# A change to a kernel

A Trainium2 kernel in raw Bass. Each change is traced through the code before it is run; then its result is given, and at the end why.

## The inputs

From the reference program:

~~~python
kernel_name = 'mk_xattn_seq_d2_seqx_r4_a7b5fe'
~~~

The reference program's inputs, by name, type and shape:

~~~text
x: float32 [16, 128, 512]
ctx_2048: float32 [16, 128, 512]
mask_1x1xSxS2_fc1: float32 [1, 1, 128, 128]
mask_Bx1xSxS2_ff1: float32 [16, 1, 128, 128]
mask_BxS2_bf1: bool [16, 128]
L0_xattn_ln1_s: float32 [512]
L0_xattn_ln1_b: float32 [512]
L0_xattn_w_qkv: float32 [512, 1536]
L0_xattn_b_qkv: float32 [1536]
L0_xattn_w_ao: float32 [512, 512]
L0_xattn_b_ao: float32 [512]
L0_xattn_ln2_s: float32 [512]
L0_xattn_ln2_b: float32 [512]
L0_xattn_w_q: float32 [512, 512]
L0_xattn_b_q: float32 [512]
L0_xattn_w_kv: float32 [512, 1024]
L0_xattn_b_kv: float32 [1024]
L0_xattn_w_co: float32 [512, 512]
L0_xattn_b_co: float32 [512]
L0_xattn_ln3_s: float32 [512]
L0_xattn_ln3_b: float32 [512]
L0_xattn_w1: float32 [512, 2048]
L0_xattn_b1: float32 [2048]
L0_xattn_w2: float32 [2048, 512]
L0_xattn_b2: float32 [512]
L1_xattn_Wq: float32 [512, 512]
L1_xattn_Wk: float32 [512, 512]
L1_xattn_Wv: float32 [512, 512]
L1_xattn_Wo: float32 [512, 512]
L1_xattn_ln_gamma: float32 [512]
L1_xattn_ln_beta: float32 [512]
L1_xattn_gate: float32 [1]
~~~

## The kernel

This version passes the check below. Parts that the changes do not touch are left out, as marked.

~~~python
from collections import namedtuple
from contextlib import ExitStack
import concourse.bass as bass
from concourse import mybir
NB, T, H = 16, 128, 512
NH, HD = 16, 32
KC = H // 128
GB = 2
GT = GB * T
NG = NB // GB
FF = 4 * H
NPAIR = FF // 256
# ... lines 13 to 17 left out
A, B, D = 0, 1, 2
# ... lines 19 to 27 left out
HALVES = ([("q", 0), ("q", 1), ("k", 0), ("k", 1), ("v", 0), ("v", 1)],
# ... lines 29 to 35 stand in the diff
    return ln_fill(2, q, (q + 1) % 2)
def raw_fill(phase, q, buf):
    return Fill(None, phase, q, buf, 8 * (phase == D) + q)
def attention_steps(phase):
    steps = []
    for b in range(NB):
        odd, q = b % 2, b // 2
        fill, units = None, [None] * 3
# ... lines 44 to 59 left out
        if b < 12 or (phase == A and b < 14):
            units = [(phase, q + 1, 3 * odd + i) for i in range(3)]
        elif phase == A:
# ... lines 63 to 74 stand in the diff
    _next = STEPS[_p][1:] + (STEPS[B][:1] if _p == A else [])
    STEPS[_p] = [s._replace(ahead=n.fill) for s, n in zip(STEPS[_p], _next)] + STEPS[_p][len(_next):]
FILLS = ([ln_fill(0, 0, 0), ln_fill(0, 1, 1)] + [s.fill for p in (A, B) for s in STEPS[p] if s.fill]
         + [mlp_fill(q) for q in range(1, NG)] + [ln_fill(3, 0, 1), raw_fill(D, 0, 0), ln_fill(3, 1, 1)]
# ... lines 79 to 85 stand in the diff
        NB: [(14, 0), (14, 1), (14, 2), (14, 3)]}
# ... lines 87 to 93 left out
STAGED = [[] for _ in range(STG)]
# ... lines 95 to 123 left out
    return PLACE[phase, q, n] % 2 if (phase, q, n) in PLACE else n % 2
# ... lines 125 to 131 stand in the diff
def build(nc, x, enc, mask_a, mask_b, mask_d, weights, columns, rows, gate, ident_in, out):
# ... lines 133 to 135 left out
    with ExitStack() as ctx:
        def sb(name, shape, dt=f32):
            return ctx.enter_context(nc.sbuf_tensor(name, shape, dt))
        def sem(name):
            return ctx.enter_context(nc.semaphore(name))
# ... lines 141 to 145 left out
        chi = sb("context_hi", [128, 2, 512], f32r)
        clo = sb("context_lo", [128, 2, 512], f32r)
        qT = sb("qT", [128, 2, KC, GT])
# ... lines 149 to 155 stand in the diff
        mbias = sb("mask_bias", [128, 2, T])
# ... lines 157 to 165 left out
        total = sb("total", [128, 2, NH])
        rtotal = sb("rtotal", [128, 2, NH])
        rsumT = sb("row_sums_transposed", [NH, T])
        ctxn = sb("context", [128, 512])
        gatec = sb("gate", [128, 2])
        ps = ctx.enter_context(nc.psum_tensor("psum", [128, 8, 512], f32))
        S_BANK, F_BANK, T_BANK, U_BANK = 0, 2, 4, 6
        spread = nc.dram_tensor("row_sums_spread", (4, KC * T), f32, kind="Internal").ap()
# ... lines 174 to 185 left out
        s_rst = sem("row_sums_stored")
        s_rsp = sem("row_sums_spread")
        s_scores = sem("scores")
        s_half = sem("half_unit_projected")
        s_tr = sem("prob_transposed")
        s_r = sem("row_sums_transposed")
        s_pv = sem("prob_times_v")
# ... lines 193 to 196 left out
        s_w2 = sem("w2_applied")
# ... lines 198 to 200 left out
        s_exp = sem("exps")
        s_pta = sem("probT_by_act")
        s_rc = sem("row_sums_out")
        s_chi = sem("ctx_hi")
        s_qk = sem("qk_out")
        s_va = sem("v_out_by_act")
# ... lines 207 to 211 left out
        s_th = sem("tanh")
# ... lines 213 to 219 left out
        s_mb2 = sem("mask_bias_inf")
# ... lines 221 to 226 stand in the diff
        s_v = sem("v_out")
        s_x = sem("stream_updated")
        s_in = sem("tanh_argument")
        s_gy = sem("gelu_twice")
        s_ghi = sem("gelu_hi")
        s_glo = sem("gelu_lo")
# ... lines 233 to 239 left out
        heads = lambda v: v.rearrange("p (h n) -> p h n", n=T)
# ... lines 241 to 243 left out
        slot_of = lambda unit: unit % SLOTS
# ... lines 245 to 251 stand in the diff
            return F_BANK if fill in STEP_FILLS else T_BANK
# ... lines 253 to 258 left out
        def sp_program():
# ... lines 260 to 279 left out
            def load_residual(slot, n, stream, row):
                if n > 0:
                    sp.wait_ge(s_store[slot], 16 * n)
                sp.dma_start(res[:, slot, :], xs[stream][bass.ds(row * T, T), :]).then_inc(s_res[slot], 16)
            def store_residual(slot, count, stream, row):
                sp.wait_ge(s_x, count)
                sp.dma_start(xs[stream][bass.ds(row * T, T), :], res[:, slot, :]).then_inc(s_store[slot], 16)
# ... lines 287 to 295 left out
            def store_row_sums(g):
                sp.wait_ge(s_rc, g + 1)
                if g:
                    sp.wait_ge(s_rsp, 64 * g)
                sp.dma_start(spread.rearrange("j (c n) -> (j c) n", c=KC), rsumT[:, :]).then_inc(s_rst, 16)
            def spread_row_sums(g):
                sp.wait_ge(s_rst, 16 * (g + 1))
                if g:
# ... lines 304 to 330 stand in the diff
            for c in range(KC):
# ... lines 332 to 344 left out
            for st in STEPS[A]:
                step(st)
                if st.b == 13:
                    sp.wait_ge(s_v, 16)
# ... lines 349 to 360 stand in the diff
                load_chunk((13, c))
# ... lines 362 to 383 left out
            load_mask(D, 0)
# ... lines 385 to 390 stand in the diff
            def half_out(phase, q, n):
                name, half = HALVES[phase][n]
                if name != "v":
                    pe.wait_ge(s_qk, qk_count(phase, q, n))
                elif phase == D:
                    pe.wait_ge(s_va, 2 * q + half + 1)
                else:
                    pe.wait_ge(s_v, 16 * phase + 2 * q + half + 1)
            def project(phase, q, n, bank, parts=(0, 1)):
# ... lines 400 to 435 left out
                if 1 in parts:
                    mm.then_inc(s_half, 1)
            def scores(g, before):
                phase, q, half, gp = g // 16, (g % 16) // 2, g % 2, (g // 2) % 2
# ... lines 440 to 447 stand in the diff
                    pe.wait_ge(s_x, 48)
# ... lines 449 to 455 left out
            def fill_out(fill):
                if fill.ln is None:
                    pe.wait_ge(s_rlo, 2 * fill.n + 2)
                else:
# ... lines 460 to 466 stand in the diff
                    else:
# ... lines 468 to 473 stand in the diff
                mm.then_inc(s_tr, 1)
# ... lines 475 to 506 stand in the diff
                elif fill in STEP_FILLS:
                    pe.wait_ge(s_masked, 2 * before + 2)
# ... lines 509 to 516 stand in the diff
                    else:
# ... lines 518 to 552 left out
            def w2(p):
# ... lines 554 to 559 left out
                for t in range(GB):
                    acc = 2 * (1 - g % 2) + t
# ... lines 562 to 570 stand in the diff
                        tok = slice(GT * e + T * t, GT * e + T * t + T)
# ... lines 572 to 585 left out
            def step(i, st):
                phase, b = st.phase, st.b
# ... lines 588 to 638 stand in the diff
                    row_sums(g - 1)
# ... lines 640 to 713 stand in the diff
                    pe.transpose(ps[:, U_BANK + 1, 128 * (k % 4):128 * (k % 4) + 128], ident[:, :], ident[:, :])
# ... lines 715 to 750 left out
            for phase in (A, B):
                for i, st in enumerate(STEPS[phase]):
                    if phase == A and i == 0:
                        half_out(A, 0, 2)
                        half_out(A, 0, 3)
# ... lines 756 to 763 stand in the diff
                w1_bank_free(p)
# ... lines 765 to 791 left out
        def act_program():
            def split(chunk):
                unit, c = chunk
                slot = slot_of(unit)
                buf, n = STAGE_OF[chunk]
                act.wait_ge(s_raw[buf], 16 * n)
                if c == 0 or unit in (12, 13, 14):
                    slot_free(unit)
                act.activation(whi[:, slot, c, :], raw[:, buf, :], ACT.Copy).then_inc(s_whi, 1)
# ... lines 801 to 831 left out
            def v_out(q, n):
                half = HALVES[D][n][1]
# ... lines 834 to 840 stand in the diff
                    qk_out(phase, q, n)
                elif phase == D:
# ... lines 843 to 853 stand in the diff
                act.wait_ge(s_max, 2 * g + quarter // 2 + 1)
# ... lines 855 to 861 left out
            def row_sums_out(g):
                act.wait_ge(s_r, g + 1)
                if g:
                    act.wait_ge(s_rst, 16 * g)
# ... lines 866 to 877 stand in the diff
                act.wait_ge(s_ft, 2 * fill.n + 2)
# ... lines 879 to 902 left out
            def tanh(p):
                act.wait_ge(s_in, p + 1)
                act.activation(hw(p), hw(p), ACT.Tanh, scale=GELU_A * GELU_C).then_inc(s_th, 1)
            def hidden_out(p):
# ... lines 907 to 920 left out
                if p >= 4:
# ... lines 922 to 962 stand in the diff
                    split(st.weight)
# ... lines 964 to 969 stand in the diff
                    prob_out(g - 1, 0)
                    hidden_out(2 * b - 28)
# ... lines 972 to 1020 stand in the diff
            act.wait_ge(s_power, 1)
# ... lines 1022 to 1051 left out
            last_steps_of_b()
# ... lines 1053 to 1059 stand in the diff
                hidden_out(p)
# ... lines 1061 to 1082 left out
        def dve_program():
            def split(chunk):
                unit, c = chunk
                slot = slot_of(unit)
                buf, n = STAGE_OF[chunk]
                dve.wait_ge(s_whi, HI_COUNT[chunk])
                dve.tensor_tensor(wlo[:, slot, c, :], raw[:, buf, :], whi[:, slot, c, :].bitcast(f32),
                                  ALU.subtract).then_inc(s_wlod, 1)
# ... lines 1091 to 1134 left out
            def make_mask_bias(g):
# ... lines 1136 to 1140 left out
                if phase == D:
# ... lines 1142 to 1146 left out
                    dve.tensor_scalar(mbias[:, par, :], mbias[:, par, :], 4.0, None, ALU.mult).then_inc(s_mb2, 1)
            def mask_scores(g, h):
                phase, b, par = g // 16, g % 16, g % 2
# ... lines 1150 to 1156 stand in the diff
                for c in (2 * h, 2 * h + 1):
# ... lines 1158 to 1171 left out
            def inverse_sums(g):
                par = g % 2
                dve.wait_ge(s_exp, 4 * g + 4)
                if g >= 2:
                    dve.wait_ge(s_r, g - 1)
                dve.reciprocal(rtotal[:, par, :].rearrange("p (j c) -> p c j", c=KC),
# ... lines 1178 to 1197 stand in the diff
                    return
                bank = U_BANK + unit_bank(phase, q, n)
# ... lines 1200 to 1206 stand in the diff
                                  ALU.add).then_inc(s_v, 1)
            def stream(g):
# ... lines 1209 to 1214 left out
                else:
                    dve.wait_ge(s_resb, g + 1)
                    dve.tensor_tensor(res[:, par, :], ps[:, U_BANK + 1, :], res[:, par, :], ALU.add).then_inc(s_x, 1)
            def gelu_hi(p):
# ... lines 1219 to 1228 stand in the diff
            def gelu_lo(p):
                dve.wait_ge(s_ghi, p + 1)
                dve.scalar_tensor_tensor(clo[:, gelu_buffer(p), :], hw(p), 0.5, chi[:, gelu_buffer(p), :].bitcast(f32),
                                         ALU.mult, ALU.subtract).then_inc(s_glo, 1)
            def tanh_argument(p):
                dve.wait_ge(s_sq, p + 1)
                dve.scalar_tensor_tensor(hw(p), hw(p), 1.0 / GELU_A, hx(p), ALU.add, ALU.mult).then_inc(s_in, 1)
            def mlp_out(g):
                for t in range(GB):
# ... lines 1238 to 1356 stand in the diff
# ... lines 1357 to 1408 left out
            for phase in (A, B):
                for st in STEPS[phase]:
                    if phase == A or st.b < 14:
# ... lines 1412 to 1420 stand in the diff
# ... lines 1421 to 1453 left out
        def pool_program():
            def split(chunk):
                unit, c = chunk
                slot = slot_of(unit)
                buf, n = STAGE_OF[chunk]
                pool.wait_ge(s_whi, HI_COUNT[chunk])
                pool.tensor_tensor(wlo[:, slot, c, :], raw[:, buf, :], whi[:, slot, c, :].bitcast(f32),
                                   ALU.subtract).then_inc(s_wlo, 1)
# ... lines 1462 to 1476 left out
            def add_mask_bias(g):
                phase, par = g // 16, g % 2
                mb = mbias[:, par if phase == B else 0, :]
                for h in range(2):
# ... lines 1481 to 1484 left out
                    pool.tensor_tensor(half, half, mb.unsqueeze(1).to_broadcast([128, 8, T]), ALU.add).then_inc(s_biased, 1)
            def residual_bias(slot, loads, name):
                pool.wait_ge(s_res[slot], 16 * loads)
# ... lines 1488 to 1502 stand in the diff
# ... lines 1503 to 1505 left out
# ... lines 1506 to 1518 stand in the diff
# ... lines 1519 to 1571 left out
def kernel(x, ctx_2048, mask_1x1xSxS2_fc1, mask_Bx1xSxS2_ff1, mask_BxS2_bf1, **p):
# ... lines 1573 to 1596 left out
    args = [nc.dram_tensor(k, v.shape, mybir.dt.from_np(v.dtype), kind="ExternalInput").ap() for k, v in arrays.items()]
# ... lines 1598 to 1601 left out
~~~

## The check

Each version is built for the chip and then run in the instruction-level simulator with its race detector on. The run must end, and the outputs must be finite and agree with the reference within bounds. A version can fail by a data race, a semaphore race, a deadlock, NaN or inf, wrong values, a read of memory that it has not written, or a refusal by the build. The simulator fills memory that was never written with NaN and refuses most reads of bytes that still belong to an earlier tile.

## Change 1, to the kernel above

~~~diff
--- before.py
+++ after.py
@@ -29,7 +29,7 @@
           [("k", 0), ("k", 1), ("v", 0), ("v", 1), ("q", 0), ("q", 1)],
           [("k", 0), ("k", 1), ("v", 0), ("v", 1), ("q", 0), ("q", 1)])
 Fill = namedtuple("Fill", "ln phase q buf n")
-Step = namedtuple("Step", "phase b cur prev units fill weight ahead")
+Step = namedtuple("Step", "phase b prev ends units fill weight ahead")
 def ln_fill(ln, q, buf):
     return Fill(ln, (A, B, None, D)[ln], q, buf, 8 * ln + q)
 def mlp_fill(q):
@@ -63,12 +63,12 @@
             units = [(B, 0, 3 * odd + i) for i in range(3)]
         elif b < 14:
             units = [(phase, 7, (0, 4)[odd]), (phase, 7, (1, 5)[odd]), None]
+        elif phase == B:
+            units = [None, (phase, 7, (2, 3)[odd]), None]
         else:
-            units = [None, (phase, 7, (2, 3)[odd]), None]
+            units = [(phase, 7, (2, 3)[odd]), None, None]
         weight = None if phase == D or (phase == B and b >= 14) else (b // 4 + (4, 8)[phase], b % 4)
-        steps.append(Step(phase, b, True, b > 0 or phase == B, units, fill, weight, None))
-    if phase != A:
-        steps.append(Step(phase, NB, False, True, [None] * 3, None, None, None))
+        steps.append(Step(phase, b, b > 0 or phase == B, b > 1 or phase == B, units, fill, weight, None))
     return steps
 STEPS = [attention_steps(p) for p in (A, B, D)]
 for _p in (A, B, D):
@@ -79,7 +79,6 @@
          + [s.fill for s in STEPS[D] if s.fill])
 BEFORE = dict(zip(FILLS[1:], FILLS))
 STEP_FILLS = ({s.fill for p in (A, B, D) for s in STEPS[p] if s.fill} | {ln_fill(3, 1, 1)}) - {FILLS[2]}
-LATE_SUMS = (1, 16, 33)
 CHUNKS = [(u, c) for u in (2, 0, 1, 3) for c in range(KC)]
 CHUNKS += [_s.weight for _s in STEPS[A] + STEPS[B] if _s.weight]
 LATE = {14: [(11, 2), (12, 3), (12, 0), (12, 1)], 15: [(12, 2), (11, 3), (13, 0), (13, 1)],
@@ -125,7 +124,7 @@
 def hidden_bank(p):
     return 0 if p < 4 else p % 2
 def gelu_buffer(p):
-    return 1 if p == 0 else p % 2
+    return 1 if p < 3 else (p + 1) % 2
 LAST_SPLITS = {2: (16, 0), 3: (16, 2), 4: (17, 0), 5: (17, 2), 6: (18, 0), 7: (18, 2)}
 def qk_count(phase, q, n):
     return 32 * phase + 4 * q + (n if phase == A or n < 2 else n - 2) + 1
@@ -149,7 +148,6 @@
         kT = sb("kT", [128, 2, KC, GT])
         vv = sb("v", [128, 2, GB, H])
         prob = sb("prob", [128, 2, NH * T])
-        probT = sb("probT", [128, 2, 512])
         lnx = sb("ln_tile", [128, 2, H])
         res = sb("residual", [128, 2, H])
         msk = sb("mask", [128, 2, T])
@@ -221,6 +219,8 @@
         s_masked = sem("masked")
         s_max = sem("row_max")
         s_rt = sem("row_sum_inverse")
+        s_rq = sem("last_row_sum_inverse")
+        s_scaled = sem("last_rows_scaled")
         s_cx = sem("ctx_normalised")
         s_ptd = sem("probT_by_dve")
         s_clo = sem("ctx_lo")
@@ -245,7 +245,7 @@
         def item(st):
             return 16 * st.phase + st.b
         def row_sum_bank(g):
-            return U_BANK if g in (46, 47) else U_BANK + 1
+            return U_BANK if g in (0, 32) else U_BANK + 1
         def out_bank(g):
             return U_BANK if g == 47 else U_BANK + 1
         def fill_bank(fill):
@@ -304,27 +304,30 @@
                     sp.wait_ge(s_clo, 2 * g)
                 for j in range(4):
                     sp.dma_start(ctxn[32 * j:32 * j + 32, :], spread[j:j + 1, :].to_broadcast([32, KC * T])).then_inc(s_rsp, 16)
+            def load_stream(g):
+                load_residual(g % 2, g // 2 + (8 if g >= 32 else 0), g // 16 + (g >= 32), g % 16)
+            def store_stream(g):
+                store_residual(g % 2, g + 1 + (16 if g >= 32 else 0), g // 16 + 1 + (g >= 32), g % 16)
             def step(st):
-                if st.prev:
-                    g = item(st) - 1
-                    load_residual(g % 2, g // 2 + (8 if g >= 32 else 0), g // 16 + (g >= 32), g % 16)
+                g = item(st)
+                if st.ends and g not in (2, 34):
+                    store_stream(g - 3)
+                if st.ends:
+                    load_stream(g - 2)
                 if st.weight:
                     load_chunk(st.weight)
-                if st.cur and st.phase != A and st.b < NB - 1:
+                if st.phase != A and st.b < NB - 1:
                     load_mask(st.phase, st.b + 1)
-                if st.phase == B and st.b in (14, 15, NB):
+                if st.phase == B and st.b >= 14:
                     load_chunk(LATE[st.b][3])
                 if st.prev:
-                    store_row_sums(item(st) - 1)
-                    spread_row_sums(item(st) - 1)
-                if st.ahead and item(st) > 0:
+                    store_row_sums(g - 1)
+                    spread_row_sums(g - 1)
+                if st.ahead and g > 0:
                     load_tiles(st.ahead)
-                if st.phase == B and st.b in (13, 14, 15):
+                if st.phase == B and st.b >= 13:
                     for chunk in LATE[st.b + 1][:3]:
                         load_chunk(chunk)
-                if st.prev:
-                    g = item(st) - 1
-                    store_residual(g % 2, g + 1 + (16 if g >= 32 else 0), g // 16 + 1 + (g >= 32), g % 16)
             load_tiles(FILLS[0])
             sp.dma_start(ident[:, :], ident_in).then_inc(s_first, 16)
             sp.dma_start(cols[:, :], columns).then_inc(s_first, 16)
@@ -349,12 +352,19 @@
                     sp.dma_start(brow[:, ROW_SLOT["B_v"], :], bias_row("B_v")).then_inc(s_row, 16)
             load_mask(B, 0)
             for st in STEPS[B]:
-                if st.b == NB:
-                    load_tiles(mlp_fill(1))
                 step(st)
-                if st.b == 0:
+                if st.b == 1:
                     sp.wait_ge(s_resb, 16)
                     sp.dma_start(brow[:, ROW_SLOT["B_o"], :], bias_row("B_o")).then_inc(s_row, 16)
+            load_tiles(mlp_fill(1))
+            store_stream(29)
+            load_stream(30)
+            load_chunk(LATE[NB][3])
+            store_row_sums(31)
+            spread_row_sums(31)
+            store_stream(30)
+            load_stream(31)
+            store_stream(31)
             sp.wait_ge(s_v, 32)
             sp.dma_start(brow[:, ROW_SLOT["C_o"], :], bias_row("C_o")).then_inc(s_row, 16)
             for c in (2, 3):
@@ -385,6 +395,13 @@
             load_tiles(STEPS[D][0].fill)
             for st in STEPS[D]:
                 step(st)
+            for g in (45, 46, 47):
+                store_stream(g)
+                if g < 47:
+                    load_stream(g + 1)
+                if g == 45:
+                    store_row_sums(46)
+                    spread_row_sums(46)
             for p in range(2):
                 sp.wait_ge(s_store[p], 16 * 32)
         def pe_program():
@@ -440,8 +457,6 @@
                 pe.wait_ge(s_qk, 32 * phase + 4 * q + 4)
                 if g % 16 or phase == B:
                     pe.wait_ge(s_masked, 2 * g)
-                if g >= 2:
-                    pe.wait_ge(s_cx, 2 * (g - 2) + 2)
                 if before:
                     fill_out(before)
                 if g == 32:
@@ -460,7 +475,10 @@
                     pe.wait_ge(s_y, fill.n + 1)
             def transpose_prob(g, c, before):
                 bank = T_BANK + c % 2
-                pe.wait_ge(s_exp, 4 * g + c + 1)
+                if g == 47:
+                    pe.wait_ge(s_scaled, c + 1)
+                else:
+                    pe.wait_ge(s_exp, 4 * g + c + 1)
                 if c >= 2:
                     if c % 2 == 0:
                         pe.wait_ge(s_pta, 2 * g + 1)
@@ -468,6 +486,8 @@
                         pe.wait_ge(s_ptd, 2 * g + 1)
                 elif before:
                     fill_out(before)
+                else:
+                    pe.wait_ge(s_cx, 2 * (g - 1) + c + 1)
                 for j in range(4):
                     s = T * (4 * c + j)
                     mm = pe.transpose(ps[:, bank, T * j:T * j + T], prob[:, g % 2, s:s + T], ident[:, :])
@@ -475,32 +495,28 @@
             def row_sums(g):
                 pe.wait_ge(s_rt, g + 1)
                 if g in (0, 32):
-                    half_out(g // 16, 1 if g == 0 else 0, 1)
-                elif g not in (46, 47):
-                    pe.wait_ge(s_x, g if g < 32 else g + 16)
+                    half_out(g // 16, 1, 3)
+                elif g in (1, 33):
+                    half_out(g // 16, 1, 4)
+                else:
+                    pe.wait_ge(s_x, g - 1 if g < 32 else g + 15)
                 pe.transpose(ps[0:NH, row_sum_bank(g), 0:T], rtotal[:, g % 2, :], ident[:, :]).then_inc(s_r, 1)
             def row_sums_out(g):
                 pe.wait_ge(s_rc, g + 1)
-            def times_v(g, c):
+            def times_v(g):
                 phase, q, gp, half = g // 16, (g % 16) // 2, (g // 2) % 2, g % 2
-                if c % 2 == 0:
-                    pe.wait_ge(s_pta, 2 * g + c // 2 + 1)
-                else:
-                    pe.wait_ge(s_ptd, 2 * g + c // 2 + 1)
-                if c == 0:
-                    if g % 16 != 15 or phase == A:
-                        pe.wait_ge(s_masked, 2 * (g + 1) + 2)
-                    else:
-                        pe.wait_ge(s_cx, 2 * (g - 1) + 2)
-                    if phase == D:
-                        pe.wait_ge(s_va, 2 * q + half + 1)
-                    else:
-                        pe.wait_ge(s_v, 16 * phase + 2 * q + half + 1)
-                for j in range(4):
-                    o = (4 * c + j) * HD
-                    mm = pe.matmul(ps[32 * j:32 * j + 32, c // 2, T * c:T * c + T], vv[:, gp, half, o:o + HD],
-                                   probT[:, c % 2, T * j:T * j + T], start=True, stop=True)
-                mm.then_inc(s_pv, 1)
+                pe.wait_ge(s_pta, 2 * g + 2)
+                pe.wait_ge(s_ptd, 2 * g + 2)
+                if phase == D:
+                    pe.wait_ge(s_va, 2 * q + half + 1)
+                else:
+                    pe.wait_ge(s_v, 16 * phase + 2 * q + half + 1)
+                for c in range(KC):
+                    for j in range(4):
+                        h = 4 * c + j
+                        mm = pe.matmul(ps[32 * j:32 * j + 32, T_BANK + c // 2, T * c:T * c + T], vv[:, gp, half, h * HD:h * HD + HD],
+                                       prob[:, g % 2, T * h:T * h + T], start=True, stop=True)
+                    mm.then_inc(s_pv, 1)
             def fill_transpose(fill, before):
                 if fill == ln_fill(3, 1, 1):
                     pe.wait_ge(s_x, 32 + 2 * (NG - 1))
@@ -509,8 +525,7 @@
                 elif isinstance(before, Fill):
                     fill_out(before)
                 elif before is not None:
-                    pe.wait_ge(s_pta, 2 * before + 2)
-                    pe.wait_ge(s_ptd, 2 * before + 2)
+                    pe.wait_ge(s_cx, 2 * before + 2)
                 for t in range(GB):
                     if fill.ln is None:
                         pe.wait_ge(s_rawx[t], 16 * (fill.n + 1))
@@ -562,9 +577,7 @@
                     if j == 0:
                         if g == 0:
                             pe.wait_ge(s_masked, 64)
-                        elif g == 1:
-                            pe.wait_ge(s_cx, 64)
-                        else:
+                        elif g > 1:
                             pe.wait_ge(s_x, 32 + 2 * (g - 2) + t + 1)
                     n = 0
                     for e in range(2):
@@ -588,51 +601,44 @@
                 g = item(st)
                 steps = STEPS[phase]
                 was = steps[i - 1] if i else (STEPS[A][-1] if phase == B else None)
-                if st.cur:
-                    if g == 32:
-                        scores(g, ln_fill(3, 1, 1))
-                    else:
-                        scores(g, was.fill if was and was.fill in STEP_FILLS else None)
-                if st.units[0]:
-                    if was and (was.units[2] or was.units[0]):
-                        half_out(*(was.units[2] or was.units[0]))
-                    project(*st.units[0], U_BANK)
+                if st.ends:
+                    times_v(g - 2)
+                if g == 32:
+                    scores(g, ln_fill(3, 1, 1))
+                else:
+                    scores(g, was.fill if was and was.fill in STEP_FILLS else None)
+                if was and (was.units[2] or was.units[0]):
+                    half_out(*(was.units[2] or was.units[0]))
+                project(*st.units[0], U_BANK)
+                if st.prev and not st.ends:
+                    project(*st.units[1], U_BANK + 1)
                 if g == 0:
                     fill_transpose(st.fill, FILLS[1])
                 if st.prev:
-                    if g not in LATE_SUMS:
-                        row_sums(g - 1)
+                    row_sums(g - 1)
                     transpose_prob(g - 1, 0, {1: FILLS[2], 33: raw_fill(D, 0, 0)}.get(g))
-                    transpose_prob(g - 1, 1, None)
-                    if g in LATE_SUMS:
-                        row_sums(g - 1)
+                    transpose_prob(g - 1, 1, {1: FILLS[2], 33: raw_fill(D, 0, 0)}.get(g))
                 if st.fill and g:
                     fill_transpose(st.fill, g)
-                if st.units[1]:
-                    if st.prev:
+                if st.ends or not st.prev:
+                    if st.ends:
                         row_sums_out(g - 1)
-                    project(*st.units[1], U_BANK + 1, (0,))
+                    project(*st.units[1], U_BANK + 1)
                 if st.prev:
-                    times_v(g - 1, 0)
-                    times_v(g - 1, 1)
                     transpose_prob(g - 1, 2, None)
                     transpose_prob(g - 1, 3, None)
-                if st.units[1]:
-                    project(*st.units[1], U_BANK + 1, (1,))
                 if st.units[2]:
                     half_out(*st.units[0])
-                    project(*st.units[2], U_BANK, (0,))
-                if st.prev:
-                    times_v(g - 1, 2)
-                    times_v(g - 1, 3)
-                if st.units[2]:
-                    project(*st.units[2], U_BANK, (1,))
-                if st.prev:
+                    if st.prev and not st.ends:
+                        row_sums_out(g - 1)
+                    project(*st.units[2], U_BANK)
+                if st.ends:
                     half_out(*st.units[1])
-                    project_out(g - 1)
+                    project_out(g - 2)
             def last_steps_of_b():
                 for b in (14, 15):
                     g, unit = 16 + b, (B, 7, b - 12)
+                    times_v(g - 2)
                     scores(g, mlp_fill(0) if b == 14 else None)
                     w1_bank_free(2 * b - 28)
                     w1(2 * b - 28)
@@ -640,74 +646,59 @@
                     transpose_prob(g - 1, 0, None)
                     transpose_prob(g - 1, 1, None)
                     row_sums_out(g - 1)
-                    project(*unit, U_BANK + 1, (0,))
-                    times_v(g - 1, 0)
-                    times_v(g - 1, 1)
+                    project(*unit, U_BANK + 1)
                     transpose_prob(g - 1, 2, None)
                     transpose_prob(g - 1, 3, None)
-                    project(*unit, U_BANK + 1, (1,))
                     w1_bank_free(2 * b - 27)
-                    w1(2 * b - 27, (0,))
-                    times_v(g - 1, 2)
-                    times_v(g - 1, 3)
-                    w1(2 * b - 27, (1,))
+                    w1(2 * b - 27)
                     half_out(*unit)
-                    project_out(g - 1)
+                    project_out(g - 2)
+                times_v(30)
+                w2(0)
                 row_sums(31)
                 transpose_prob(31, 0, None)
                 transpose_prob(31, 1, None)
-                w2(0)
-                times_v(31, 0)
-                times_v(31, 1)
+                row_sums_out(31)
+                project_out(30)
                 transpose_prob(31, 2, None)
                 transpose_prob(31, 3, None)
-                times_v(31, 2)
-                times_v(31, 3)
+                w1_bank_free(4)
+                w1(4)
+                times_v(31)
                 w2(1)
-                row_sums_out(31)
                 project_out(31)
             def last_steps_of_d():
+                times_v(44)
                 scores(46, None)
                 row_sums(45)
                 transpose_prob(45, 0, None)
                 transpose_prob(45, 1, None)
-                row_sums_out(45)
-                project(D, 7, 2, U_BANK + 1, (0,))
-                times_v(45, 0)
-                times_v(45, 1)
+                half_out(D, 7, 4)
+                project(D, 7, 2, U_BANK)
                 transpose_prob(45, 2, None)
                 transpose_prob(45, 3, None)
-                project(D, 7, 2, U_BANK + 1, (1,))
-                times_v(45, 2)
-                times_v(45, 3)
+                half_out(D, 7, 5)
+                row_sums_out(45)
+                project_out(44)
+                times_v(45)
                 scores(47, None)
                 half_out(D, 7, 2)
-                project_out(45)
+                project(D, 7, 3, U_BANK)
                 row_sums(46)
                 transpose_prob(46, 0, None)
                 transpose_prob(46, 1, None)
-                pe.wait_ge(s_x, 62)
-                project(D, 7, 3, U_BANK + 1, (0,))
-                times_v(46, 0)
-                times_v(46, 1)
+                row_sums_out(46)
+                project_out(45)
                 transpose_prob(46, 2, None)
                 transpose_prob(46, 3, None)
-                project(D, 7, 3, U_BANK + 1, (1,))
-                times_v(46, 2)
-                times_v(46, 3)
+                times_v(46)
+                transpose_prob(47, 0, None)
+                transpose_prob(47, 1, None)
                 half_out(D, 7, 3)
                 project_out(46)
-                row_sums_out(46)
-                transpose_prob(47, 0, None)
-                transpose_prob(47, 1, None)
-                times_v(47, 0)
-                times_v(47, 1)
                 transpose_prob(47, 2, None)
-                row_sums(47)
                 transpose_prob(47, 3, None)
-                times_v(47, 2)
-                times_v(47, 3)
-                row_sums_out(47)
+                times_v(47)
                 project_out(47)
             def warm_up(times):
                 for k in range(times):
@@ -756,8 +747,6 @@
                     if phase == A or st.b < 14:
                         step(i, st)
             last_steps_of_b()
-            w1_bank_free(4)
-            w1(4)
             w2(2)
             for p in range(5, NG * NPAIR):
                 g, jp = divmod(p, NPAIR)
@@ -834,7 +823,7 @@
                 bank = U_BANK + unit_bank(D, q, n)
                 turn = 16 + q
                 act.wait_ge(s_half, half_count(D, q, n))
-                act.wait_ge(s_pv, 4 * (2 * (turn - 2) + 2))
+                act.wait_ge(s_pv, 4 * (2 * (turn - 2) + half + 1))
                 act.activation(vv[:, q % 2, half, :], ps[:, bank, :], ACT.Copy).then_inc(s_va, 1)
             def half_out(phase, q, n):
                 if HALVES[phase][n][0] != "v":
@@ -843,11 +832,7 @@
                     v_out(q, n)
             def prob_out(g, c):
                 act.wait_ge(s_tr, 4 * g + c + 1)
-                if c == 0 and g:
-                    act.wait_ge(s_pv, 4 * (g - 1) + 3)
-                elif c:
-                    act.wait_ge(s_pv, 4 * g + 1)
-                act.activation(probT[:, 0, :], ps[:, T_BANK, :], ACT.Copy).then_inc(s_pta, 1)
+                act.activation(prob[:, g % 2, 512 * c:512 * c + 512], ps[:, T_BANK, :], ACT.Copy).then_inc(s_pta, 1)
             def exps(g, quarter, part=None):
                 par = g % 2
                 P = prob[:, par, :]
@@ -866,12 +851,15 @@
                 act.activation(rsumT[:, :], ps[0:NH, row_sum_bank(g), 0:T], ACT.Copy).then_inc(s_rc, 1)
             def context_hi(g, h):
                 half = slice(256 * h, 256 * h + 256)
-                act.wait_ge(s_cx, 2 * g + h + 1)
+                if g == 47:
+                    act.wait_ge(s_pv, 4 * g + 2 * h + 2)
+                else:
+                    act.wait_ge(s_cx, 2 * g + h + 1)
                 if g == 32:
                     act.wait_ge(s_w2, NG * NPAIR)
                 elif g:
                     act.wait_ge(s_o, g)
-                act.activation(chi[:, 0, half], ctxn[:, half], ACT.Copy).then_inc(s_chi, 1)
+                act.activation(chi[:, 0, half], ps[:, T_BANK + h, half] if g == 47 else ctxn[:, half], ACT.Copy).then_inc(s_chi, 1)
             def fill_scale(fill):
                 g0, b0 = COL[LN_NAME[fill.ln] + "_s"], COL[LN_NAME[fill.ln] + "_b"]
                 bank = fill_bank(fill)
@@ -922,41 +910,30 @@
                     act.wait_ge(s_glo, p - 3)
                 act.activation(hw(p), hx(p), ACT.Square).then_inc(s_sq, 1)
             def step(st):
-                phase, b, g = st.phase, st.b, item(st)
-                if st.prev and g not in LATE_SUMS:
+                g = item(st)
+                if st.ends:
+                    context_hi(g - 2, 0)
+                    context_hi(g - 2, 1)
+                half_out(*st.units[0])
+                if st.prev and not st.ends:
+                    half_out(*st.units[1])
+                if st.prev:
                     row_sums_out(g - 1)
-                if st.units[0]:
-                    half_out(*st.units[0])
-                if st.prev:
                     prob_out(g - 1, 0)
-                if g in LATE_SUMS:
-                    row_sums_out(g - 1)
                 if st.fill:
                     fill_out(st.fill)
-                if not st.prev and st.units[1]:
+                if not st.prev:
                     half_out(*st.units[1])
-                if st.cur:
-                    exps(g, 0)
+                exps(g, 0)
+                if st.ends:
+                    half_out(*st.units[1])
                 if st.prev:
                     prob_out(g - 1, 2)
-                elif st.units[2]:
+                exps(g, 1)
+                if st.units[2]:
                     half_out(*st.units[2])
-                if st.cur:
-                    exps(g, 1)
-                if st.prev:
-                    context_hi(g - 1, 0)
-                if st.prev and st.units[1]:
-                    half_out(*st.units[1])
-                if st.cur:
-                    exps(g, 2, 0)
-                if st.prev:
-                    context_hi(g - 1, 1)
-                if st.cur:
-                    exps(g, 2, 1)
-                if st.prev and st.units[2]:
-                    half_out(*st.units[2])
-                if st.cur:
-                    exps(g, 3)
+                exps(g, 2)
+                exps(g, 3)
                 if g == 1:
                     split(STEPS[A][0].weight)
                 if st.weight and g:
@@ -964,6 +941,8 @@
             def last_steps_of_b():
                 for b in (14, 15):
                     g = 16 + b
+                    context_hi(g - 2, 0)
+                    context_hi(g - 2, 1)
                     for chunk in LATE[b][:3]:
                         split(chunk)
                     row_sums_out(g - 1)
@@ -972,49 +951,48 @@
                     exps(g, 0)
                     prob_out(g - 1, 2)
                     exps(g, 1)
-                    context_hi(g - 1, 0)
-                    exps(g, 2, 0)
-                    context_hi(g - 1, 1)
-                    exps(g, 2, 1)
                     hidden_out(2 * b - 27)
+                    exps(g, 2)
                     exps(g, 3)
                     split(LATE[b][3])
                     tanh(b - 14)
+                context_hi(30, 0)
+                context_hi(30, 1)
+                for chunk in LATE[NB][:2]:
+                    split(chunk)
                 row_sums_out(31)
                 prob_out(31, 0)
-                for chunk in LATE[NB][:2]:
-                    split(chunk)
+                tanh(2)
+                split(LATE[NB][2])
                 prob_out(31, 2)
-                for chunk in LATE[NB][2:]:
-                    split(chunk)
-                tanh(2)
+                split(LATE[NB][3])
+                hidden_out(4)
                 context_hi(31, 0)
                 context_hi(31, 1)
             def last_steps_of_d():
+                context_hi(44, 0)
+                context_hi(44, 1)
                 row_sums_out(45)
                 prob_out(45, 0)
                 exps(46, 0)
                 prob_out(45, 2)
                 exps(46, 1)
+                half_out(D, 7, 2)
+                exps(46, 2)
+                exps(46, 3)
                 context_hi(45, 0)
-                v_out(7, 2)
-                exps(46, 2, 0)
                 context_hi(45, 1)
-                exps(46, 2, 1)
-                exps(46, 3)
                 row_sums_out(46)
                 prob_out(46, 0)
                 exps(47, 0)
+                half_out(D, 7, 3)
                 prob_out(46, 2)
                 exps(47, 1)
-                v_out(7, 3)
                 context_hi(46, 0)
-                exps(47, 2, 0)
+                exps(47, 2)
                 context_hi(46, 1)
-                exps(47, 2, 1)
                 exps(47, 3)
                 prob_out(47, 0)
-                row_sums_out(47)
                 prob_out(47, 2)
                 context_hi(47, 0)
                 context_hi(47, 1)
@@ -1053,7 +1031,6 @@
             split((13, 2))
             split((13, 3))
             tanh(3)
-            hidden_out(4)
             for p in range(5, NG * NPAIR):
                 g, jp = divmod(p, NPAIR)
                 tanh(p - 1)
@@ -1150,7 +1127,7 @@
                 P = prob[:, par, :]
                 dve.wait_ge(s_scores, g + 1)
                 if g >= 2:
-                    dve.wait_ge(s_tr, 4 * (g - 2) + 4)
+                    dve.wait_ge(s_pv, 4 * (g - 2) + 4)
                 if phase == D:
                     dve.wait_ge(s_mb2, b + 1)
                 other = msk[:, par if phase == B else 0, :] if phase != D else mbias[:, par, :]
@@ -1178,20 +1155,17 @@
                                total[:, par, :].rearrange("p (c j) -> p c j", j=4)).then_inc(s_rt, 1)
             def prob_out(g, c):
                 dve.wait_ge(s_tr, 4 * g + c + 1)
-                if c == 1 and g:
-                    dve.wait_ge(s_pv, 4 * (g - 1) + 4)
-                elif c == 3:
-                    dve.wait_ge(s_pv, 4 * g + 2)
-                dve.tensor_copy(probT[:, 1, :], ps[:, T_BANK + 1, :]).then_inc(s_ptd, 1)
+                dve.tensor_copy(prob[:, g % 2, 512 * c:512 * c + 512], ps[:, T_BANK + 1, :]).then_inc(s_ptd, 1)
             def context(g, h):
                 half = slice(256 * h, 256 * h + 256)
                 dve.wait_ge(s_pv, 4 * g + 2 * h + 2)
                 dve.wait_ge(s_rsp, 64 * (g + 1))
-                dve.tensor_tensor(ctxn[:, half], ps[:, h, half], ctxn[:, half], ALU.mult).then_inc(s_cx, 1)
+                dve.tensor_tensor(ctxn[:, half], ps[:, T_BANK + h, half], ctxn[:, half], ALU.mult).then_inc(s_cx, 1)
             def context_lo(g, h):
                 half = slice(256 * h, 256 * h + 256)
                 dve.wait_ge(s_chi, 2 * g + h + 1)
-                dve.tensor_tensor(clo[:, 0, half], ctxn[:, half], chi[:, 0, half].bitcast(f32), ALU.subtract).then_inc(s_clo, 1)
+                dve.tensor_tensor(clo[:, 0, half], ps[:, T_BANK + h, half] if g == 47 else ctxn[:, half],
+                                  chi[:, 0, half].bitcast(f32), ALU.subtract).then_inc(s_clo, 1)
             def v_out(phase, q, n):
                 name, half = HALVES[phase][n]
                 if name != "v" or phase == D:
@@ -1200,7 +1174,7 @@
                 turn = 8 * phase + q
                 dve.wait_ge(s_half, half_count(phase, q, n))
                 if turn >= 2:
-                    dve.wait_ge(s_pv, 4 * (2 * (turn - 2) + 2))
+                    dve.wait_ge(s_pv, 4 * (2 * (turn - 2) + half + 1))
                 if phase == B and q == 0:
                     dve.wait_ge(s_row, 16)
                 dve.tensor_tensor(vv[:, q % 2, half, :], ps[:, bank, :], brow[:, ROW_SLOT["AB"[phase] + "_v"], :],
@@ -1219,10 +1193,10 @@
                 dve.wait_ge(s_th, p + 1)
                 dve.scalar_tensor_tensor(hw(p), hw(p), 1.0, hx(p), ALU.add, ALU.mult).then_inc(s_gy, 1)
                 dve.wait_ge(s_gy, p + 1)
-                if p == 1:
-                    dve.wait_ge(s_w2, 1)
-                elif p == 2:
+                if p == 3:
                     dve.wait_ge(s_o, 32)
+                elif p in (1, 2):
+                    dve.wait_ge(s_w2, p)
                 elif p:
                     dve.wait_ge(s_w2, p - 1)
                 dve.tensor_scalar(chi[:, gelu_buffer(p), :], hw(p), 0.5, None, ALU.mult).then_inc(s_ghi, 1)
@@ -1238,119 +1212,128 @@
                     dve.wait_ge(s_w2, NPAIR * (g + 1))
                     dve.wait_ge(s_resb, 32 + 2 * g + t + 1)
                     dve.tensor_tensor(res[:, t, :], ps[:, 2 * (1 - g % 2) + t, :], res[:, t, :], ALU.add).then_inc(s_x, 1)
+            def scale_rows(g, quarter):
+                par = g % 2
+                hs = slice(4 * quarter, 4 * quarter + 4)
+                P = heads(prob[:, par, 512 * quarter:512 * quarter + 512])
+                dve.wait_ge(s_exp, 4 * g + quarter + 1)
+                if quarter == 0:
+                    dve.wait_ge(s_r, g - 1)
+                dve.reciprocal(rtotal[:, par, hs], total[:, par, hs]).then_inc(s_rq, 1)
+                dve.wait_ge(s_rq, quarter + 1)
+                dve.tensor_tensor(P, P, rtotal[:, par, hs].unsqueeze(2).to_broadcast([128, 4, T]), ALU.mult).then_inc(s_scaled, 1)
             def step(st):
                 phase, b, g = st.phase, st.b, item(st)
-                if st.cur:
-                    make_mask_bias(g)
-                    mask_scores(g, 0)
-                if st.prev and g != 1:
+                if st.ends:
+                    context(g - 2, 0)
+                    context(g - 2, 1)
+                make_mask_bias(g)
+                mask_scores(g, 0)
+                mask_scores(g, 1)
+                if st.prev:
                     inverse_sums(g - 1)
-                if st.cur:
-                    mask_scores(g, 1)
-                if g == 1:
-                    inverse_sums(0)
+                if st.ends:
+                    context_lo(g - 2, 0)
+                    context_lo(g - 2, 1)
                 if st.prev:
                     prob_out(g - 1, 1)
-                if st.cur:
-                    row_max(g, 0)
-                if st.units[0]:
-                    v_out(*st.units[0])
+                v_out(*st.units[0])
+                row_max(g, 0)
                 if st.fill and st.fill.ln is None:
                     fill_split(st.fill)
-                if st.cur:
-                    row_max(g, 1)
-                if st.fill and st.fill.ln is not None and st.fill != mlp_fill(0):
+                row_max(g, 1)
+                if st.fill and st.fill.ln is not None:
                     fill_split(st.fill)
                 if st.prev:
                     prob_out(g - 1, 3)
-                if st.fill == mlp_fill(0):
-                    fill_split(st.fill)
-                if st.units[1]:
-                    v_out(*st.units[1])
-                if st.prev:
-                    context(g - 1, 0)
-                late = phase == B and b == 12
-                if st.ahead and st.ahead.ln is not None and not late:
+                v_out(*st.units[1])
+                if st.ahead and st.ahead.ln is not None:
                     statistics(st.ahead)
-                if st.prev:
-                    context_lo(g - 1, 0)
-                    context(g - 1, 1)
-                    context_lo(g - 1, 1)
-                if late:
-                    statistics(st.ahead)
-                if st.ahead and st.ahead.ln is not None:
                     normalise(st.ahead)
                 if st.units[2]:
                     v_out(*st.units[2])
-                if st.prev:
-                    stream(g - 1)
+                if st.ends:
+                    stream(g - 2)
             def last_steps_of_b():
                 for b in (14, 15):
                     g = 16 + b
+                    context(g - 2, 0)
+                    context(g - 2, 1)
                     make_mask_bias(g)
                     mask_scores(g, 0)
+                    mask_scores(g, 1)
                     inverse_sums(g - 1)
-                    mask_scores(g, 1)
+                    context_lo(g - 2, 0)
+                    context_lo(g - 2, 1)
                     prob_out(g - 1, 1)
                     row_max(g, 0)
                     row_max(g, 1)
                     prob_out(g - 1, 3)
                     v_out(B, 7, b - 12)
-                    context(g - 1, 0)
                     if b == 15:
                         gelu_hi(0)
-                    context_lo(g - 1, 0)
-                    context(g - 1, 1)
-                    context_lo(g - 1, 1)
-                    if b == 15:
                         gelu_lo(0)
                     tanh_argument(b - 14)
-                    stream(g - 1)
+                    stream(g - 2)
+                context(30, 0)
+                context(30, 1)
                 inverse_sums(31)
+                context_lo(30, 0)
+                context_lo(30, 1)
                 prob_out(31, 1)
                 tanh_argument(2)
-                prob_out(31, 3)
                 gelu_hi(1)
                 gelu_lo(1)
+                stream(30)
+                prob_out(31, 3)
                 tanh_argument(3)
                 context(31, 0)
+                context(31, 1)
                 context_lo(31, 0)
-                context(31, 1)
                 context_lo(31, 1)
+                gelu_hi(2)
+                gelu_lo(2)
+                tanh_argument(4)
                 stream(31)
             def last_steps_of_d():
+                context(44, 0)
+                context(44, 1)
                 make_mask_bias(46)
                 mask_scores(46, 0)
+                row_max(46, 0)
+                mask_scores(46, 1)
+                row_max(46, 1)
                 inverse_sums(45)
-                mask_scores(46, 1)
+                context_lo(44, 0)
+                context_lo(44, 1)
                 prob_out(45, 1)
-                row_max(46, 0)
-                row_max(46, 1)
                 prob_out(45, 3)
+                make_mask_bias(47)
+                stream(44)
                 context(45, 0)
-                make_mask_bias(47)
-                context_lo(45, 0)
                 context(45, 1)
-                context_lo(45, 1)
                 mask_scores(47, 0)
                 row_max(47, 0)
                 mask_scores(47, 1)
                 row_max(47, 1)
                 inverse_sums(46)
+                context_lo(45, 0)
+                context_lo(45, 1)
+                prob_out(46, 1)
+                scale_rows(47, 0)
                 stream(45)
-                prob_out(46, 1)
                 prob_out(46, 3)
+                scale_rows(47, 1)
                 context(46, 0)
+                context(46, 1)
                 context_lo(46, 0)
-                context(46, 1)
                 context_lo(46, 1)
-                inverse_sums(47)
+                prob_out(47, 1)
+                scale_rows(47, 2)
+                scale_rows(47, 3)
                 stream(46)
-                prob_out(47, 1)
                 prob_out(47, 3)
-                context(47, 0)
                 context_lo(47, 0)
-                context(47, 1)
                 context_lo(47, 1)
                 stream(47)
             def first_statistics(t):
@@ -1412,9 +1395,6 @@
                         step(st)
             last_steps_of_b()
             statistics(mlp_fill(1))
-            gelu_hi(2)
-            gelu_lo(2)
-            tanh_argument(4)
             normalise(mlp_fill(1))
             gelu_hi(3)
             gelu_lo(3)
@@ -1488,15 +1468,17 @@
                 if name == "B_o" and loads == 9:
                     pool.wait_ge(s_row, 32)
                 pool.tensor_tensor(res[:, slot, :], res[:, slot, :], brow[:, ROW_SLOT[name], :], ALU.add).then_inc(s_resb, 1)
+            def attention_residual(g):
+                residual_bias(g % 2, g // 2 + 1, "AB"[g // 16] + "_o")
             def step(st):
                 phase, b, g = st.phase, st.b, item(st)
-                if st.cur and phase != D:
+                if phase != D:
                     add_mask_bias(g)
                 if g == 0:
                     split((3, 2))
                     split((3, 3))
-                if st.prev and g - 1 < 32:
-                    residual_bias((g - 1) % 2, (g - 1) // 2 + 1, "AB"[(g - 1) // 16] + "_o")
+                if st.ends and phase != D:
+                    attention_residual(g - 2)
                 if st.fill and st.fill.ln is not None:
                     fill_lo(st.fill)
                 if st.ahead and st.ahead.ln is not None:
@@ -1506,13 +1488,16 @@
                 if st.weight and g:
                     split(st.weight)
             def last_steps_of_b():
-                for b in (14, 15, NB):
+                for b in (14, 15):
                     g = 16 + b
-                    if b < NB:
-                        add_mask_bias(g)
-                    residual_bias((g - 1) % 2, (g - 1) // 2 + 1, "B_o")
+                    add_mask_bias(g)
+                    attention_residual(g - 2)
                     for chunk in LATE[b]:
                         split(chunk)
+                attention_residual(30)
+                for chunk in LATE[NB]:
+                    split(chunk)
+                attention_residual(31)
             def mlp_residual(g):
                 for t in range(GB):
                     residual_bias(t, 16 + g + 1, "C_o")
~~~

### Trace

1. Hunks in order.
 - Step tuple: `cur` goes and `ends` comes; the NB step is removed from STEPS; units for b>=14 move in D; `LATE_SUMS` goes.
 - `gelu_buffer` is 1 for p<3, else (p+1)%2. `probT` is removed.
 - Semaphores `s_rq` and `s_scaled` are added. `row_sum_bank` is U_BANK for 0 and 32, else U_BANK+1.
 - SP: residual load and store are delayed, with a B epilogue and a D epilogue.
 - PE: `scores` loses its `s_cx` wait, transposes gain one, `times_v` reads `prob` and writes T_BANK, and steps and tails are reordered.
 - ACT and DVE: `prob_out` writes `prob` in place, context reads T_BANK, item 47 gets `scale_rows`, and the tails are reordered.
 - Pool: `attention_residual` is delayed by one item.

2. Could transposes overwrite PV results in banks 4 and 5? `times_v(g-2)` opens PE step g. `transpose_prob(g-1, 0)` then waits `s_cx >= 2*(g-2)+1`, which is `context(g-2, 0)`, and c=1 waits for h=1. At g=2 that is 1 and 2. At g=17 it is 31 and 32. At g=1 and g=33 the `before` fill wait replaces it for both banks, and no new PV result is pending at that point. In the other direction, `times_v(g)` waits for `s_pta` and `s_ptd` at 2g+2, so both readers of the transposes are finished. T_BANK is ordered.

3. Scores occupy banks 0 to 3, and PV no longer uses 0 and 1. `scores(g)` waits `s_masked >= 2g`, the consumer of the previous scores. The removed `s_cx` wait guarded only the old PV banks.

4. In-place `prob`: `transpose_prob(g, c)` reads 512 columns, `prob_out` waits `s_tr >= 4g+c+1`, then writes those same columns. `mask_scores(g)` rewrites the buffer after `s_pv >= 4*(g-2)+4`, the last PV read. `times_v(g-2)` runs before `scores(g)`, so no cycle arises.

5. `vv` reuse: `v_out` waits for `2*(turn-2)+half+1` items. For A in odd step g, half 1 gives g-1 items, so `times_v(g-2)`, issued at the start of that step. For B and D, n=2 in an even step g also gives g-1 items. Both are reachable. `times_v` itself waits for its own V half.

6. U banks. Step 1 puts (A,1,3) in U_BANK and (A,1,4) in U_BANK+1. `row_sums(0)` goes to U_BANK after `half_out(0,1,3)`. Unit 5 follows `row_sums_out(0)`. At step 2, `row_sums(1)` takes U_BANK+1 after `half_out(0,1,4)`. In the middle, `row_sums(k)` waits `s_x >= k-1`, which is `stream(k-2)`, and that matches `project_out(g-3)` for k=g-1. For k=45 the value is 60: 48 earlier updates plus D items 32 to 43. Each agrees. The PLACE and `half_count` lines are left out.

7. GELU buffers: p=0, 1, 2 use buffer 1 and p=3 uses 0. `gelu_hi(1)` waits `s_w2 >= 1`, `gelu_hi(2)` waits 2, and `gelu_hi(3)` waits `s_o >= 32`, since attention uses buffer 0. For p=4, buffer 1 waits `s_w2 >= 3`. PE issues `w2(0)` before the transposes of 31 and `w2(1)` after `times_v(31)`, while DVE asks for the latter only after `context_lo(31, 1)`. No cycle shows.

8. `scale_rows(47)`: `s_exp >= 189` precedes the first quarter. `s_r >= 46` means `row_sums(45)` has released `rtotal[:, 1]`. `s_rq` orders reciprocal before multiply, and `transpose_prob(47, c)` waits `s_scaled >= c+1`. Both operands are f32 in SBUF on VectorE with full partitions, which is legal. `context_hi(47)` and `context_lo(47)` then read T_BANK, with `s_pv` and `s_chi` ordering them. Item 47 therefore needs no row-sum spread.

9. The SP row sums are counted next. `step` executes `if st.prev: store_row_sums(g - 1)` and `spread_row_sums(g - 1)`. In B, g runs 16 to 31, giving sums 15 to 30, and the epilogue adds 31. That is exactly one each. In D, `prev` is true for b=1 to 15, so g=33 to 47 give sums 32 to 46. Then the epilogue, at g == 45, calls `store_row_sums(46)` and `spread_row_sums(46)` again. Is the last step perhaps cut short? The loop is `for st in STEPS[D]: step(st)`, STEPS[D] has b=0 to 15, and `step` carries no exclusion for 47. Item 46 is handled twice.

10. What orders the second pair? The first store waits `s_rc >= 47` and `s_rsp >= 2944` (64*46), and raises `s_rst` to 752 (16*47). The first spread waits `s_rst >= 752` and `s_clo >= 92`, and issues four DMAs that read DRAM `spread` and write `ctxn`, towards `s_rsp` 3008. The second store waits only `s_rc >= 47` and `s_rsp >= 2944`, both already met. It writes `spread` with no wait on the first four reads. Between them stand `store_stream(45)`, with `s_x >= 62`, and `load_stream(46)`. `stream(45)` depends on `project_out(45)` and the residual of 45, and DVE issues it before `context(46, 0)`, the first wait for 3008. So neither supplies an order. The Trainium skill's DMA page states that two DMAs on the same engine or queue are not ordered, and that only the completion semaphore orders them.

11. The second spread waits `s_rst >= 752`, met by the first store, so it may read `spread` while the second store is still writing it. It also waits `s_clo >= 92`, item 45 only, and rewrites `ctxn`. Meanwhile `context(46, h)` reads and writes `ctxn` after `s_rsp >= 3008`, and `context_hi(46)` and `context_lo(46)` read it. Nothing orders these with the second broadcast. The values could also become wrong, since raw inverse sums may land over normalised context. Increments of the second spread can help meet 3008 as well, which touches a semaphore race, but the unguarded DRAM write is issued before them.

12. Is there a hang before that? SP at g=47 waits for `s_rc` 47. PE reaches `row_sums(46)` needing `s_rt` 47 and `s_x` 61. `stream(44)` precedes it on DVE, and load 44 was issued in SP step 46. ACT `row_sums_out(46)` follows `context_hi(45)`, whose `s_o >= 45` comes from `project_out(44)`, earlier on PE. It proceeds, so the run reaches the duplicate.

13. Weighing: the main pipeline rearrangement closes at the places traced. The duplicate row-sum store and spread of item 46 in the D epilogue occurs on every schedule and lacks any order against the first spread's reads and against the `ctxn` users. It ranks first. The semaphore ambiguity and possible wrong values follow from it. The forecast is a data race near the end of phase D, on DRAM `spread` or on `ctxn`.

Verdict before the run: it fails with a data race (chance of passing: 5 in 100).

### Result

The version failed with a data race.

~~~text
RaceCondition: Single-core race (core 0)
WRITE(row_sums_spread) without proper synchronization with prior op READ(row_sums_spread) that updates row_sums_spread to 2960, but this WRITE only waited on row_sums_spread >= 2944. Both are SDMA packets (numbered per (queue, engine) ring, over the whole run, in the order their producers registered them): prior is packets on HWDGE queue of SP (qSPDynamicHW) engines 0,1,2,3,4,5,6,7,8,9,10,11,12,13,14,15 (#565 on engine 0); current is packets on HWDGE queue of SP (qSPDynamicHW) engines 0,1,2,3,4,5,6,7,8,9,10,11,12,13,14,15 (#571 on engine 0): the two DMAs spray these bytes over their engines di [cut]
Prior Instruction I-1116 :  SP DMACopy wait:S[ctx_lo]>=92 out=[dt.float32@context_set:[[512, 32], [1, 512]]] in=[dt.float32@row_sums_spread_set:[[0, 32], [1, 512]]] queue=qSPDynamicHW mode=Copy oob_is_err=True cce_op=AluOpType.bypass single_packet=False ant_dge_precooked=True  update:S[row_sums_spread]+=16
Current Instruction I-1126 :  SP DMACopy wait:S[row_sums_spread]>=2944 out=[dt.float32@row_sums_spread_set:[[128, 16], [1, 128]]] in=[dt.float32@row_sums_transposed_set:[[128, 16], [1, 128]]] queue=qSPDynamicHW mode=Copy oob_is_err=True cce_op=AluOpType.bypass single_packet=False ant_dge_precooked=True  update:S[row_sums_stored]+=16
~~~

## Trying a fix

Steps 9 and 10 found this. The prior I-1116, waiting `ctx_lo>=92`, is a broadcast of item 46; the current I-1126 is its second store, waiting only 2944 where that read gives 2960. The message is cut after the engine list. The `g == 45` block must go.

~~~diff
--- before.py
+++ after.py
@@ -400,7 +400,4 @@
                 if g < 47:
                     load_stream(g + 1)
-                if g == 45:
-                    store_row_sums(46)
-                    spread_row_sums(46)
             for p in range(2):
                 sp.wait_ge(s_store[p], 16 * 32)
~~~

`step` at g = 47 still stores and spreads item 46, so `s_rst` ends at 752 and `s_rsp` at 3008, as `context(46, h)` expects; item 47 needs neither. Stores 45 to 47 keep their order and loads. The remaining risk is a fault in the tail that this race hid, such as `project_out(46)` reusing the bank of `project_out(45)`; `stream(45)` precedes `context(46, 0)` on VectorE, which likely orders it. A pass is probable. Chance of passing: 89 in 100.

The patched version passed the check.

The run confirms that with the `g == 45` block gone the check ends without a race or hang; the patched version was not run on a chip. The patch cures the fault and adds no wait, and nothing of the change is given up: item 46 keeps its store and spread in `step`. The forecast's order for `project_out(46)` rests on left-out lines, as its "likely" admits; the pass shows no fault there but does not name the wait. B's epilogue passes 31 once and needs no mending.

## Why change 1 failed

The deciding rule rests on the Trainium skill's DMA page, which step 10 cites: nothing orders DMAs across engines, so these two need a wait that proves the first one's reads complete, such as `s_rsp >= 3008`. Within one ring a later packet's write does come after an earlier packet's read, but the two DMAs here spray the shared bytes over their 16 engines differently, so that order does not cover the pair. The wait `64 * g` covers all earlier spreads only while each item is passed once. In the kernel before the change, `step` did that, with a last step at `NB`.

A chip could be harmed (not run). The repeated store writes the same `rsumT` bytes, but the repeated broadcast rewrites `ctxn` unordered with `context(46, h)`, `context_hi` and `context_lo`. Raw inverse sums can replace normalised context.

The trace in hindsight. Step 9 decided it by counting D's sums 32 to 46 and then the repeated 46. Step 10 named the pair that was reported, and its count of the waits holds. Its wording of the rule is too broad, since one ring does order a later write after an earlier read.

Step 3 is too broad: "`scores(g)` waits `s_masked >= 2g`". The guard is `if g % 16 or phase == B`, so g = 0 and g = 32 skip it, and 32 has `pe.wait_ge(s_x, 48)`.

Step 6 left `PLACE` and `half_count` open because their lines are left out. The patched version leaves those parts unchanged and passes the check. The `ctxn` overwrite and early 3008 of step 11 were not reported. The patched version has neither, since the second spread is gone.

To carry over. When a trailing loop step is folded into an epilogue, list every item index that the loop and the epilogue each pass to a counted helper. A repeated index repeats a wait that is already met, and that wait does not order the repeat after the DMAs of the first pass.
